# A change to a kernel

A Trainium2 kernel in raw Bass. Each change is traced through the code before it is run; then its result is given, and at the end why.

## The inputs

The reference program's inputs, by name, type and shape:

~~~text
x: float32 [8, 512, 32, 32]
L0_conv_Wq: float32 [512, 512]
L0_conv_bq: float32 [512]
L0_conv_Wk: float32 [512, 512]
L0_conv_bk: float32 [512]
L0_conv_Wv: float32 [512, 512]
L0_conv_bv: float32 [512]
L1_conv_weight: float32 [512, 512, 3, 3]
L1_conv_bias: float32 [512]
L1_conv_mask_weight: float32 [512]
L1_conv_filter: float32 [512, 1]
~~~

## The kernel

This version passes the check below. Parts that the changes do not touch are left out, as marked.

~~~python
from contextlib import ExitStack
import numpy as np
import concourse.bass as bass
from concourse import mybir
F32 = mybir.dt.float32
F16 = mybir.dt.float16
I32 = mybir.dt.int32
ALU = mybir.AluOpType
ACT = mybir.ActivationFunctionType
AX = mybir.AxisListType
P = 128
B, C, HW = 8, 512, 32
S = HW * HW
NC = C // P
HALF = 512
# ... lines 16 to 21 left out
HPI = S // TOK
HPH = HALF // TOK
# ... lines 24 to 35 left out
PAIRS = B // 2
# ... lines 37 to 41 left out
NPOS = 6
U_AT = (0, 2, 3, 4, 5, 1)
# ... lines 44 to 61 left out
def ring_items(u, nxt, prev, v_units, stat):
    first = sum(MAX_QUOTA[:u])
    tiles = [("max", first + k) for k in range(MAX_QUOTA[u])] if nxt else []
    at = {"a": tiles[0:1], "b": tiles[1:2], "c": tiles[2:]}
    at["d"] = [("value", u // 2)] if v_units and u % 2 else []
    if u in stat:
        at["d"].append(("stat", stat.index(u)))
    if prev and u == 2:
        at["d"].append(("den", 0))
    if prev == "direct":
        at["d"] = [x for x in at["d"] if x[0] != "den"]
    return at
# ... lines 74 to 98 left out
def build(nc, x, wqT, wkT, wvT, chan, bv, wcu, const, out):
    x_img = x.rearrange("b (c p) s -> b p c s", p=P)
    out_img = out.rearrange("b (c p) s -> b p c s", p=P)
    x1 = nc.dram_tensor("x1_scratch", (B, C, S), F32, kind="Internal").ap()
    u_dram = nc.dram_tensor("u_scratch", (P, NPOS * 2, UQ * UC), F16, kind="Internal").ap()
    u_unit = u_dram.rearrange("p a (q n) -> q p a n", n=UC)
    x1_pair = x1.rearrange("(g i) (c p) s -> g c p i s", p=P, i=2)
# ... lines 106 to 109 left out
    with top:
# ... lines 111 to 138 left out
        s1 = {n: sem(n) for n in (
# ... lines 140 to 142 left out
            "min_done", "min_clear", "shift_made", "shift_sent", "shift_row", "scores_full", "exp_done", "pv_done", "sum0", "sum1",
# ... lines 144 to 205 left out
        xn32 = sb(st1, "xn32", [P, HALF], F32)
# ... lines 207 to 213 left out
        for half in range(2):
            if half == 1:
                u_g = sb(st1, "u_g", [P, 3, UC], F32)
                u_t = sb(st1, "u_t", [P, 2, UC], F32)
                u_w = [sb(st1, f"u_w{n}", [P, 2, 2, UC], F16) for n in range(3)]
            own = [(val, "val", [P, HPH, C], F32), (xr, "xr", [P, NC, HALF], F32)] + [
                (v, name, [P, SEG, HALF], F16) for v, name in ((k_a, "k_a"), (q_a, "q_a"), (k_b, "k_b"), (q_b, "q_b"))]
            for v, name, shape, dt in own if half == 0 else own[2:] + own[:2]:
                v.append(sb(st1, f"{name}{half}", shape, dt))
        prob = sb(st1, "prob", [P, 8, 512], F32)
        psum_acc = sb(st1, "prob_sum", [P, 2, 2, 512], F32)
        nmax = sb(st1, "nmax", [P, SEG, 2], F32)
        nmin = sb(st1, "nmin", [P, SQ], F32)
        shift_blk = sb(st1, "shift_blk", [P, SQ], F32)
        shift = sb(st1, "shift", [SEG, TOK], F16)
        pv_sb = sb(st1, "pv_sb", [P, 512], F32)
        den_sb = sb(st1, "den_sb", [P, 512], F32)
        den_col = sb(st1, "den_col", [P, 8], F32)
        recip_col = sb(st1, "recip_col", [P, 8], F32)
        q_av, q_bv = ([v[half][:].rearrange("p (j e) t -> p e j t", e=2) for half in range(2)] for v in (q_a, q_b))
        stage = prob[:].rearrange("p (a k) n -> p a k n", a=2)
        PER_RING = HPI * (16 + 1) + 2 * HPH + 2
        def tokens(s):
            return s // HPH, slice((s % HPH) * TOK, (s % HPH + 1) * TOK)
        st1.close()
        st2 = top.enter_context(ExitStack())
        tile2 = [sb(st2, f"tile2_{n}", [P, 2, S], F32) for n in range(2)]
        r_mem = sb(st2, "r_mem", [P, K8 * RK + TJ + 1], F32)
        tab_mem = sb(st2, "tab_mem", [P, 2, K8, 4 * (TJ + 1)], F32)
        t_a = sb(st2, "t_a", [P, VN], F32)
        t_b = sb(st2, "t_b", [P, VN], F32)
        v32 = sb(st2, "v32", [P, VN], F32)
        v_ring2 = [sb(st2, "v_0", [P, 2, VN], F16)]
        u_slab = [sb(st2, f"u_slab{n}", [P, 2, NC, C], F16) for n in range(3)]
        v_ring2.append(sb(st2, "v_1", [P, 2, VN], F16))
        v_ring2.append(sb(st2, "v_2", [P, 2, VN], F16))
        u_slab.append(sb(st2, "u_slab3", [P, 2, NC, C], F16))
        v_ring2.append(sb(st2, "v_3", [P, 2, VN], F16))
        m_sum = sb(st2, "m_sum", [P, 512], F32)
        m_dif = sb(st2, "m_dif", [P, 512], F32)
        y = sb(st2, "y", [P, NC, 4, 512], F32)
# ... lines 255 to 261 stand in the diff
        r_flat = r_mem[:, 0:K8 * RK].rearrange("p (q k n) -> p k q n", k=K8, q=4)
        r_row, r_left = (r_mem[:, lo:lo + K8 * RK].rearrange("p (r w) -> p r w", w=TJ + 1) for lo in (0, TJ))
        r_blk = r_mem[:, 0:K8 * RK].rearrange("p (b n) -> p b n", n=BLK)
        QR = K8 * PW
        d_of = [r_left[:, 3 * QR - 1:4 * QR - 1, 0:TJ]] + [r_row[:, q * QR:(q + 1) * QR, 0:TJ] for q in range(4)] \
            + [r_row[:, 0:QR, 1:TJ + 1]]
        wrow, wcol = tab_mem[:, 0, :, 0:PW], tab_mem[:, 1]
        mask_v = [v[:, 0:RK].rearrange("p (q n) -> p q n", q=4) for v in (t_a, t_b)]
        def v_view(v):
            return v.rearrange("p (k h w) -> p k h w", k=K8, h=PW)
        def v_rows(v):
            return v.rearrange("p (r w) -> p r w", w=TJ)
        s2 = {n: sem(n) for n in (
            "u_loaded0", "u_loaded1", "u_loaded2", "u_loaded3", "u_used", "tile_in0", "tile_in1", "stat2_step",
            "tile_summed", "sum2_full", "sum2_free", "pad_clear", "mask_step", "tables", "r_normed", "mask_out", "mask_used",
            "relu_done", "v_step", "v_made", "v_cast", "v_split", "conv_full", "free0", "free1", "y_step",
            "final_done", "res_in0", "res_in1", "res_last0", "res_last1", "y_stored0", "y_stored1", "tile_stored0", "tile_stored1")}
        def bank_at(pos, co):
            return bank[4 * (pos % 2) + co]
        def free_sem(pos):
            return s2[f"free{pos % 2}"]
        def freed(pair, pos, co):
            return 12 * pair + 4 * (pos // 2) + co + 1
        def words(v):
            return v[:].rearrange("p u t -> p (u t)").bitcast(F32)
        block = top.enter_context(nc.Block())
        @block.sync
        def _(sp):
            for c in range(NC):
                sp.dma_start(xr[0][:, c], x_img[0][:, c, 0:HALF]).then_inc(s1[f"x_first{c}"], 16)
                sp.dma_start(xs[:, c], x_img[0][:, c, HALF:S]).then_inc(s1[f"x_first{c}"], 16)
            sp.dma_start(cst[:], const).then_inc(s_const, 16)
            sp.dma_start(prm[:], chan).then_inc(s_const, 16)
            sp.dma_start(bv_row[:], bv.partition_broadcast(P)).then_inc(s_const, 16)
            for n, (k, w) in enumerate(((1, wkT), (0, wqT), (2, wvT))):
                if n == 2:
                    sp.wait_ge(s1["w_split"], 1)
                sp.dma_start(stage[:, n % 2], w.rearrange("(c p) n -> p c n", p=P)).then_inc(s1[f"w_loaded{n % 2}"], 16)
            for c in range(NC):
# ... lines 301 to 346 left out
                    sp.wait_ge(s1["xn_hi"], 8 * img + 4)
                half = n % 2
                sp.dma_start(xs[:], x_img[img][:, :, half * HALF:(half + 1) * HALF]).then_inc(s1["x_loaded"], 16)
            def load_tile(pair, n):
                again = n >= NC
                c = (n % NC) if pair or not again else (2, 1, 0)[n - NC]
                if n < 2 and pair > 0:
                    sp.wait_ge(s2["r_normed"], K8 * (pair - 1) + 2 * (n + 3))
                summed = (0, 1, 2, 3, 0, 4, 0)[n] if pair == 0 else n - 1
                if summed > 0:
                    sp.wait_ge(s2["stat2_step"], S2_STEPS * pair + 4 * summed)
                    sp.wait_ge(s2["tile_summed"], NC * pair + summed)
                normed = 2 * (n - NC + (pair > 0))
                if again and normed > 0:
                    sp.wait_ge(s2["r_normed"], K8 * pair + normed)
                home = tile_home(pair, c, again)
                sp.dma_start(tile2[home][:], x1_pair[pair, c]).then_inc(s2[f"tile_in{home}"], 16)
            def load_slab(n):
                at, ky = U_AT[n // 3 % NPOS], n % 3
                if n >= NU:
                    m = n - NU
                    if m % 3 == 2:
                        sp.wait_ge(s2["conv_full"], NC * (m // 3 + 1))
                    else:
                        sp.wait_ge(s2["u_used"], 2 * (m // 3) + m % 3 + 1)
                sp.dma_start(u_slab[n % NU][:].rearrange("p l c n -> p l (c n)"),
                             u_dram[:, 2 * at:2 * at + 2, ky * NC * C:(ky + 1) * NC * C]).then_inc(s2[f"u_loaded{n % NU}"], 16)
            def slot(img, s, prev=True, nxt=True, more=True, ahead=True):
                t = img * 2 + s // HPH
                r = s % HPH
                unit = len(UNIT_SLOTS) * img + (UNIT_SLOTS.index(s) if s in UNIT_SLOTS else 0)
                if s - 1 in UNIT_SLOTS:
                    k = UNIT_SLOTS.index(s - 1)
                    store_unit(len(UNIT_SLOTS) * img + k, 2)
                    if more or k < len(UNIT_SLOTS) - 1:
                        load_unit(len(UNIT_SLOTS) * img + k + 1)
                if s == 3 and more and ahead:
                    load_x(img + 1, 3)
                if s == 3 and more and not ahead:
# ... lines 386 to 393 stand in the diff
                    sp.wait_ge(s1["xn_hi"], 8 * B)
                    load_tile(0, 2)
                if s == 2 and not more:
                    sp.wait_ge(s1["qk_out"], 1 + 16 * B)
# ... lines 398 to 403 stand in the diff
                    move_qk(1, t + 1, 1 - s // HPH)
                if r == 1 and (s < HPH or more):
                    sp.wait_ge(s1["x1_stored"], 16 + 16 * t)
                    if s < HPH:
                        src = x_img[img][:, :, HALF:S]
                    else:
                        src = x_img[img + 1][:, :, 0:HALF]
                    sp.dma_start(xr[1 - s // HPH][:], src).then_inc(s1[f"xr_loaded{1 - s // HPH}"], 16)
                if prev:
                    send_sums(img * HPI + s - 1)
                if s == 0 and ahead:
                    load_x(img + 1, 1)
                if s == 1 and more:
                    load_x(img + 1, 2)
                if s in UNIT_SLOTS:
                    store_unit(unit, 0)
                if nxt:
                    send_shift(img * HPI + s + 1, (s + 1) % HPI)
                if s in UNIT_SLOTS:
                    store_unit(unit, 1)
                if s == 0 and not ahead:
                    load_tile(0, 3)
                if s == 3 and not more:
                    load_tile(0, 5)
                if s == 5 and more and not ahead:
                    sp.wait_ge(s2["stat2_step"], 8)
                    sp.wait_ge(s2["tile_summed"], 2)
                    load_x(img + 1, 3)
                if r == 0 and prev:
                    if s == 0:
                        store_x1(t - 1, img - 1, 1)
                    else:
                        store_x1(t - 1, img, 0)
            sp.sem_inc(s1["x1_stored"], 16)
            for n in range(3):
                sp.sem_inc(s1[f"u_out{n}"], 16)
            sp.wait_ge(s1["kb_clear"], 6)
            move_qk(0, 0, 0, first=True)
            move_qk(1, 0, 0, first=True)
            load_unit(0)
            load_x(1, 0)
            send_shift(0, 0)
            slot(0, 0, prev=False)
            with sp.Fori(0, B - 2) as i:
                for s in range(1, HPI):
                    slot(i, s)
                slot(i + 1, 0)
            for s in range(1, HPI):
                slot(B - 2, s, ahead=False)
            slot(B - 1, 0, ahead=False)
            for s in range(1, HPI):
                slot(B - 1, s, nxt=s < HPI - 1, more=False)
            for n in range(3):
                sp.wait_ge(s1[f"u_out{n}"], 16 + 16 * UQ)
            for n in range(3):
                load_slab(n)
            send_sums(B * HPI - 1)
            store_x1(2 * B - 1, B - 1, 1)
            sp.wait_ge(s1["scores_full"], 16 * B * HPI)
            sp.wait_ge(s1["x1_stored"], 16 + 16 * 2 * B)
            def load_res(pair, co):
                if pair == PAIRS - 1 and co >= 2:
                    sp.wait_ge(s2["r_normed"], K8 * pair + 2 * (co + 1))
# ... lines 467 to 472 stand in the diff
            def store_out(pair, co):
                sp.wait_ge(s2["final_done"], NC * pair + co + 1)
                if pair == PAIRS - 1 and co >= 2:
                    sp.dma_start(out_pair[pair, co], tile2[co % 2][:]).then_inc(s2[f"tile_stored{co % 2}"], 16)
                else:
                    sp.dma_start(out_pair[pair, co], res[co % 2][:]).then_inc(s2[f"y_stored{co % 2}"], 16)
            for pair in range(PAIRS):
                for pos in range(NPOS):
                    for ky in range(3):
                        n = 3 * (NPOS * pair + pos) + ky + 3
                        if n < 3 * NPOS * PAIRS:
                            load_slab(n)
                        at = (pos, ky)
                        if pair > 0 and at == (0, 0):
                            store_out(pair - 1, 0)
                            store_out(pair - 1, 1)
                        if pair > 0 and at == (0, 1):
                            load_res(pair - 1, 2)
                            load_res(pair - 1, 3)
                        if pair > 0 and at == (1, 0):
                            store_out(pair - 1, 2)
                            store_out(pair - 1, 3)
                        if at == (4, 0):
                            load_res(pair, 0)
                            load_res(pair, 1)
# ... lines 498 to 507 stand in the diff
                            if at == (2, 2):
                                load_tile(pair + 1, 4)
                                load_tile(pair + 1, 5)
            for co in range(NC):
                store_out(PAIRS - 1, co)
            for b in range(2):
                sp.wait_ge(s2[f"y_stored{b}"], 16 * (2 * PAIRS - 1))
                sp.wait_ge(s2[f"tile_stored{b}"], 16)
        @block.tensor
        def _(pe):
            ring = Count(PER_RING)
            def take():
                b, ago = bank_turn(ring.n, PER_RING)
                if ring.n >= ago:
                    pe.wait_ge(s1["ring_free"], ring.value() + 3 - ago)
                dst = v_ring[b]
                ring.n += 1
                return dst
            def stat_item(img, k):
                dst = take()
                pe.wait_ge(s_stat, img * STAT_STEPS + (STAT_AGG, STAT_DEV)[k])
                statistics_sum(pe, dst, k, NC).then_inc(s1["ring_full"], 1)
            def first_pair_stat(k):
                dst = take()
                pe.wait_ge(s2["stat2_step"], (S2_AGG, S2_DEV)[k])
                statistics_sum(pe, dst, k, K8).then_inc(s1["ring_full"], 1)
            def project_qk(t, half, which, j, first=False):
                w = 1 - which
                if not first:
                    pe.wait_ge(s1["xn_split"], 2 + 4 * (t + 1))
                dst = qk_bank
                if first:
                    dst = (qk_bank, pv_bank)[j % 2]
                    if which + j > 0:
                        pe.wait_ge(s1["qk_out"], 4 * which + j)
                else:
                    pe.wait_ge(s1["qk_out"], 8 * t + 4 * which + j + 1)
                steps = [(a, b, c) for c in range(NC) for a, b in
                         ((w_hi, xn_hi), (w_hi, xn_lo), (w_lo, xn_hi))]
# ... lines 547 to 598 left out
            def weigh(h, s, kc):
# ... lines 600 to 602 left out
                for e in range(2):
                    pe.wait_ge(s1["exp_done"], 4 + 16 * h + 2 * kc + e + 1)
                    pe.matmul(pv_bank[e * D:(e + 1) * D, :], val[s // HPH][:, s % HPH, kc * D:(kc + 1) * D],
                              prob[:, (2 * kc + e) % 8], start=(kc == 0),
                              stop=(kc == SEG - 1)).then_inc(s1["pv_done"], 1)
# ... lines 608 to 612 left out
            def slot(img, s, prev=True, nxt=True, more=True):
                h = img * HPI + s
                t = img * 2 + s // HPH
                r = s % HPH
                proj = r < 3 and (s < HPH or more)
                for u in range(UNITS):
                    items = ring_items(u, nxt, "direct" if den_direct(s - 1, more) else prev, proj and r == 2,
                                       stat_units(s, more))
                    def run(place):
                        for kind, a in items[place]:
                            if kind == "max":
                                max_tile((s + 1) % HPI, a)
                            elif kind == "value":
                                project_value(t + 1, 1 - s // HPH, a)
                            elif kind == "stat":
                                if more:
                                    stat_item(img + 1, a)
                                else:
                                    first_pair_stat(a)
                            else:
                                den_item(h - 1, (s - 1) % 2)
                    if u == 0 and nxt and r == 3:
                        pe.wait_ge(s1["qk_moved"], 192 * (t + 2))
                    run("a")
                    scores(h, s, u, 0)
                    run("b")
                    if u == 0:
                        pe.wait_ge(s1["shift_row"], 16 * (h + 1))
                    scores(h, s, u, 1)
                    run("c")
                    if proj and r < 2 and u % 2 and (prev or s):
                        project_qk(t + 1, 1 - s // HPH, r, u // 2)
                    run("d")
                    if u == 0 and prev:
                        weigh_pair(h - 1, (s - 1) % HPI, SEG // 2 - 1, den_direct(s - 1, more))
                    if u >= 2 and u % 2 == 0:
                        weigh_pair(h, s, u // 2 - 1, den_direct(s, more))
            pe.sem_inc(s1["pv_done"], 8)
# ... lines 651 to 665 left out
            slot(0, 0, prev=False)
            with pe.Fori(0, B - 2) as i:
                ring.loop(i)
                for s in range(1, HPI):
                    slot(i, s)
                slot(i + 1, 0)
            ring.done(B - 2)
            for s in range(1, HPI):
                slot(B - 2, s)
            slot(B - 1, 0)
            for s in range(1, HPI):
                slot(B - 1, s, nxt=s < HPI - 1, more=False)
            weigh_pair(B * HPI - 1, HPI - 1, SEG // 2 - 1, True)
            def group_sum(pair, k):
                pe.wait_ge(s2["stat2_step"], S2_STEPS * pair + (S2_AGG, S2_DEV)[k])
# ... lines 681 to 692 left out
            def bank_wait(pair, pos, co):
# ... lines 694 to 696 left out
                if co == NC - 1 and pos in (2, 3) and pair < PAIRS - 1:
# ... lines 698 to 702 left out
            for pair in range(PAIRS):
                for pos in range(NPOS):
                    g = NPOS * pair + pos
                    last = g == NPOS * PAIRS - 1
                    pe.wait_ge(s2["v_split"], g + 1)
                    for ky in range(3):
# ... lines 709 to 719 left out
                        if pair < PAIRS - 1 and (pos, ky) in ((1, 1), (2, 0)):
# ... lines 721 to 727 left out
        def _(act):
            def normed(img, half, c, first=False):
                k = 4 * half + c
                act.wait_ge(s_stat, (img + 1) * STAT_STEPS)
                dst = xn32
# ... lines 733 to 756 left out
            def exp_tile(h, s, u, e, added=True):
                act.wait_ge(s1["scores_full"], 16 * h + 2 * u + e + 1)
                act.wait_ge(s1["pv_done"], 16 * h + 2 * u + e + 1)
# ... lines 760 to 770 left out
            def evacuate_pv(h):
                act.wait_ge(s1["pv_done"], 8 + 16 * (h + 1))
                act.wait_ge(s1["o_done"], h + 1)
                act.activation(pv_sb[:], pv_bank[:], ACT.Copy).then_inc(s1["pv_out"], 1)
            def unit_first(q):
                act.wait_ge(s1["u_in"], 16 * q + 16)
                act.activation(u_g[:], u_g[:], ACT.Copy, scale=WSCALE).then_inc(s1["u_act"], 1)
                act.wait_ge(s1["u_out0"], 16 * q + 16)
                act.wait_ge(s1["u_act"], 6 * q + 1)
                act.activation(u_w[0][:, :, 0], u_g[:, 0:2], ACT.Copy).then_inc(s1["u_act"], 1)
            def unit_second(q):
                act.wait_ge(s1["u_out1"], 16 * q + 16)
                act.wait_ge(s1["u_pool"], 9 + 9 * q + 4)
                act.activation(u_w[1][:, :, 0], u_t[:], ACT.Copy).then_inc(s1["u_act"], 1)
                act.activation(u_g[:, 2], u_g[:, 2], ACT.Copy, scale=2.0).then_inc(s1["u_act"], 1)
                act.activation(u_g[:, 1], u_g[:, 1], ACT.Copy, scale=4.0).then_inc(s1["u_act"], 1)
            def unit_third(q):
                act.wait_ge(s1["u_out2"], 16 * q + 16)
                act.wait_ge(s1["u_pool"], 9 + 9 * q + 8)
                act.activation(u_w[2][:, :, 0], u_t[:], ACT.Copy).then_inc(s1["u_act"], 1)
            def norm_tile(pair, n):
                c, i = n // 2, n % 2
                home = tile_home(pair, c, True)
                act.wait_ge(s2[f"tile_in{home}"], 16 * tile_loads(pair, c, True))
                act.activation(r_k[:, n, :, 1:HW + 1, 0:TJ].rearrange("p q h w -> p h w q"),
                               tile2[home][:, i].rearrange("p (h w q) -> p h w q", h=HW, q=4),
                               ACT.Identity, bias=nbias[:, n:n + 1], scale=rstd[:, n:n + 1])\
                    .then_inc(s2["r_normed"], 1)
            def relu(pair, n):
                act.wait_ge(s2["mask_used"], K8 * pair + n + 1)
                v = r_flat[:, norm_order(pair)[n]]
                act.activation(v, v, ACT.Relu).then_inc(s2["relu_done"], 1)
            def cast_v(g):
                act.wait_ge(s2["v_made"], g + 1)
                if g >= NV:
                    act.wait_ge(s2["conv_full"], NC * (g - NV + 1))
                act.activation(v_ring2[g % NV][:, 0], v32[:], ACT.Copy).then_inc(s2["v_cast"], 1)
            def evacuate_first(pair, pos, co):
                g = NPOS * pair + pos
                act.wait_ge(s2["conv_full"], NC * g + co + 1)
                if pair > 0:
# ... lines 812 to 818 stand in the diff
                for u in range(UNITS):
                    added = not den_direct(s - 1 + u // 4, more)
                    exp_tile(h, s, u, 0, added)
# ... lines 822 to 827 stand in the diff
                        qk_evacuate(t + 1, r, u // 2)
                    if s in (2, 6) and more and u % 2:
                        normed(img + 1, s // HPH, u // 2)
                    if s in UNIT_SLOTS:
                        q = len(UNIT_SLOTS) * img + UNIT_SLOTS.index(s)
                        if u == 2:
                            unit_first(q)
                        if u == 4:
                            unit_second(q)
                        if u == 6:
                            unit_third(q)
                    if not more:
                        if (s, u) == TAIL_NORM[0]:
                            act.wait_ge(s2["stat2_step"], S2_STEPS)
                            act.wait_ge(s2["pad_clear"], 3)
                        if (s, u) in TAIL_NORM:
                            norm_tile(0, norm_order(0)[TAIL_NORM.index((s, u))])
                        for n in range(K8):
                            if TAIL_RELU[n] == (s, u):
                                relu(0, n)
                        if s == 7 and u == 0:
                            act.wait_ge(s1["x1_stored"], 16 + 16 * (2 * B - 1))
                            cast_v(0)
                        if s == 7 and u == 5:
                            for n in range(3):
                                act.wait_ge(s1[f"u_out{n}"], 16 + 16 * UQ)
                            cast_v(1)
            act.sem_inc(s1["exp_done"], 4)
            act.sem_inc(s1["qk_out"], 1)
            act.sem_inc(s1["pv_out"], 1)
            act.wait_ge(s1["kb_clear"], 4)
            act.activation(mwf[D:P], q_b[0][D:P, 0, 0:NC], ACT.Identity)
            act.wait_ge(s1["w_loaded0"], 16)
            act.activation(w_hi[:, 1].rearrange("p c n -> p (c n)"), stage[:, 0].rearrange("p c n -> p (c n)"),
                           ACT.Copy, scale=WSCALE).then_inc(s1["w_hi_done"], 1)
            act.wait_ge(s_const, 48)
            for c in range(NC):
                normed(0, 0, c, first=True)
            for which in range(2):
                for j in range(NC):
                    qk_evacuate(0, which, j, first=True)
            for c in range(NC):
                normed(0, 1, c, first=True)
            for j in range(NC):
                qk_evacuate(1, 0, j)
            gather_shift(0, first=True)
            slot(0, 0, prev=False)
            with act.Fori(0, B - 2) as i:
                for s in range(1, HPI):
# ... lines 877 to 883 stand in the diff
            evacuate_pv(B * HPI - 1)
            act.wait_ge(s1["x1_stored"], 16 + 16 * 2 * B)
            cast_v(2)
            for pair in range(PAIRS):
                more = pair < PAIRS - 1
                g = NPOS * pair
                cast_v(g + 3)
                for co in range(NC):
                    evacuate_first(pair, 0, co)
                cast_v(g + 4)
                for co in range(NC):
                    evacuate_first(pair, 1, co)
                cast_v(g + 5)
                if more:
                    act.wait_ge(s2["stat2_step"], S2_STEPS * (pair + 2))
                    act.wait_ge(s2["v_made"], g + 6)
                    for n in norm_order(pair + 1):
                        norm_tile(pair + 1, n)
                for co in range(NC):
                    evacuate_first(pair, 3, co)
                if more:
                    for n in range(K8):
                        relu(pair + 1, n)
                    for n in range(3):
                        cast_v(g + 6 + n)
        @block.gpsimd
        def _(pool):
            def add_tile(h, s, kc):
                pool.wait_ge(s1["exp_done"], 4 + 16 * h + 2 * kc + 2)
                acc = psum_acc[:, s % 2, 1]
                pool.wait_ge(s1["sum1"], 7 + 7 * h + kc - 1)
                in0 = prob[:, 1] if kc == 1 else acc
                nc.gpsimd.tensor_tensor(acc, in0, prob[:, (2 * kc + 1) % 8], ALU.add).then_inc(s1["sum1"], 1)
            def divide(h):
                pool.wait_ge(s1["pv_out"], 1 + h + 1)
                pool.wait_ge(s1["recip_in"], 32 * (h + 1))
                nc.gpsimd.tensor_tensor(den_sb[:], pv_sb[:], den_sb[:], ALU.mult).then_inc(s1["o_done"], 1)
            def residual(h, s):
                half, tok = tokens(s)
# ... lines 923 to 960 left out
            def slot(img, s, prev=True, more=True):
                h = img * HPI + s
                for u in range(UNITS):
                    if not more:
                        if (s, u) in TAIL_MASK_OUT:
                            mask_tile(0, TAIL_MASK_OUT.index((s, u)))
                    if u == 0 and prev and not den_direct(s - 1, more):
                        add_tile(h - 1, (s - 1) % HPI, SEG - 1)
                    if not more:
                        if s == 3 and u == 0:
                            pool.wait_ge(s1["qk_moved"], 192 * 2 * B)
                            pool.wait_ge(s1["value_out"], B * HPI)
                            pool.wait_ge(s2["mask_step"], 6 * NC + 2)
                            nc.gpsimd.memset(r_row[:, :, TJ:TJ + 1], 0.0).then_inc(s2["pad_clear"], 1)
                            nc.gpsimd.memset(r_blk[:, :, 0:TJ], 0.0).then_inc(s2["pad_clear"], 1)
                            nc.gpsimd.memset(r_blk[:, :, BLK - TJ - 1:BLK - 1], 0.0).then_inc(s2["pad_clear"], 1)
                    if u >= 2 and not den_direct(s, more):
                        add_tile(h, s, u - 1)
                    if u == 6 and prev:
                        divide(h - 1)
                    if u == 7 and prev:
                        if s % HPH == 1:
                            pool.wait_ge(s1[f"xr_loaded{s // HPH}"], 16 * (img + 1))
                        residual(h - 1, (s - 1) % HPI)
                    if s in UNIT_SLOTS:
                        q = len(UNIT_SLOTS) * img + UNIT_SLOTS.index(s)
                        if u == 3:
                            unit_first(q)
                        if u == 5:
                            unit_second(q)
                        if u == 7:
                            unit_third(q)
                    if s == 1 and u == 6 and more:
                        root(s_stat, (img + 2) * STAT_STEPS, NC)
                    if s == 2 and u == 6 and not more:
                        root(s2["stat2_step"], S2_STEPS, K8)
# ... lines 997 to 1009 left out
            slot(0, 0, prev=False)
            with pool.Fori(0, B - 2) as i:
                for s in range(1, HPI):
                    slot(i, s)
                slot(i + 1, 0)
            for s in range(1, HPI):
                slot(B - 2, s)
            slot(B - 1, 0)
            for s in range(1, HPI):
                slot(B - 1, s, more=False)
            divide(B * HPI - 1)
            residual(B * HPI - 1, HPI - 1)
            for pair in range(1, PAIRS):
                root(s2["stat2_step"], S2_STEPS * (pair + 1), K8)
# ... lines 1024 to 1026 left out
        def _(dve):
# ... lines 1028 to 1036 left out
            moments2, aggregate2, centre2, finish2 = statistics(dve, s2["stat2_step"], step2, K8)
            def split_norm(img, half, c, first=False):
                src = psum_acc[:, c // 2, c % 2] if first else xn32[:]
# ... lines 1040 to 1085 left out
            def invert_sums(h):
                dve.wait_ge(s1["den_in"], 64 * (h + 1))
                dve.wait_ge(s1["resid_done"], h + 1)
                dve.reciprocal(recip_col[:], den_col[:]).then_inc(s1["recip_done"], 1)
# ... lines 1090 to 1103 left out
            def tile_moments(pair, c, i):
                home = tile_home(pair, c, False)
                dve.wait_ge(s2[f"tile_in{home}"], 16 * tile_loads(pair, c, False))
                for half in range(2):
                    moments2(2 * c + i, half, tile2[home][:, i, half * HALF:(half + 1) * HALF])
            def row_sums(pair, c):
                raw, _ = raw_sums(pair, c)
                chain(dve.tensor_reduce(raw[:, 0], tile2[tile_home(pair, c, False)][:].rearrange("p i (h w) -> p i h w", w=HW), AX.X, ALU.add))
            def column_sums(pair, c, i):
                raw, _ = raw_sums(pair, c)
                chain(dve.tensor_reduce(raw[:, 1, i], tile2[tile_home(pair, c, False)][:, i].rearrange("p (h w) -> p w h", w=HW), AX.X, ALU.add))
            def weigh_sums(pair, c):
                raw, raw_w = raw_sums(pair, c)
                sync()
                dve.sem_inc(s2["tile_summed"], 1)
                own = slice(2 * c, 2 * c + 2)
                chain(dve.tensor_tensor(raw_w, raw, cst[:, C_ROWI + 1:C_ROWI + 1 + HW].unsqueeze(1).unsqueeze(1)
                                        .broadcast_to([P, 2, 2, HW]), ALU.mult))
                chain(dve.tensor_reduce(mxy[:, 2, own], raw[:, 0], AX.X, ALU.add))
                sync()
                chain(dve.tensor_reduce(mxy[:, 0:2, own], raw_w, AX.X, ALU.add))
            def tile_sums(pair, c):
                row_sums(pair, c)
                for i in range(2):
                    column_sums(pair, c, i)
                weigh_sums(pair, c)
# ... lines 1130 to 1136 left out
            def centres(pair):
                dve.wait_ge(s2["stat2_step"], S2_STEPS * (pair + 1))
# ... lines 1139 to 1257 left out
            def prepare_last(co):
                own = (res, tile2)[co // 2][co % 2]
                v = own[:].rearrange("p i (n k) -> p (i n) k", k=4)
                if co < 2:
                    dve.wait_ge(s2[f"res_in{co}"], 16 * (2 * PAIRS - 1))
# ... lines 1263 to 1268 left out
            def finish_last(co):
                own = (res, tile2)[co // 2][co % 2]
                v = own[:].rearrange("p i (n k) -> p (i n) k", k=4)[:, :, 3]
                dve.wait_ge(s2["conv_full"], NC * (NPOS * PAIRS - 1) + co + 1)
                y_sync()
                add_m(v, bank_at(NPOS - 1, co)[:], 1.0 / WSCALE, v).then_inc(s2["final_done"], 1)
            def final(pair, co):
                v = res[co % 2][:].rearrange("p i (n k) -> p (i n) k", k=4)
# ... lines 1277 to 1281 left out
            def slot(img, s, prev=True, nxt=True, more=True, ahead=True):
# ... lines 1283 to 1286 left out
                for u in range(UNITS):
                    if s == 1 and u == 3 and more:
                        aggregate()
                    items = ring_items(u, nxt, "direct" if den_direct(s - 1, more) else prev, proj and r == 2,
                                       stat_units(s, more))
                    for place in "abcd":
# ... lines 1293 to 1297 left out
                        if place == "d" and u == 0 and prev and not den_direct(s - 1, more):
# ... lines 1299 to 1303 left out
                        if place == "d" and u in (1, 2) and (s == 0 and ahead or s == 1 and more):
# ... lines 1305 to 1320 left out
                    if s < HPH or more:
                        if r == 0 and u in (2, 4, 6) and (prev or s):
# ... lines 1323 to 1330 left out
                    if u == 4 and prev:
                        invert_sums(h - 1)
                    if not more or s == 0 and not ahead:
                        tail(s, u)
                    if s in (4, 5) and more and not ahead:
                        tail(s - HPI, u)
            def tail(s, u):
                if (s, u) in TAIL_TILE:
# ... lines 1339 to 1343 left out
                    else:
                        tile_moments(0, c, int(part[5]))
# ... lines 1346 to 1381 left out
            dve.wait_ge(s_const, 48)
            stat_item(0, 0)
            stat_item(0, 1)
            for n, k in enumerate((1, 0, 2)):
                if n:
                    dve.wait_ge(s1[f"w_loaded{n % 2}"], 16 * (n // 2 + 1))
                hi, lo = (t_[:, k].rearrange("p c n -> p (c n)") for t_ in (w_hi, w_lo))
                src = stage[:, n % 2].rearrange("p c n -> p (c n)")
                if n:
                    dve.tensor_scalar(hi, src, WSCALE, None, ALU.mult).then_inc(s1["w_hi_done"], 1)
                dve.wait_ge(s1["w_hi_done"], n + 1)
                dve.scalar_tensor_tensor(out=lo, in0=src, scalar=WSCALE, in1=hi,
                                         op0=ALU.mult, op1=ALU.subtract).then_inc(s1["w_split"], 1)
                if n == 0:
                    for c in range(NC):
                        split_norm(0, 0, c, first=True)
                if n == 1:
                    split_qk(0, 0, 0)
            for n in range(1, 2 * NC):
                split_qk(0, n // NC, n % NC)
            for g in range(HPH):
                split_norm(0, 1, g, first=True)
                value_item(g, 0, g)
            for m in range(16):
                max_item(0, m, first=True)
                if m in (6, 10, 14):
                    split_qk(1, 0, m // 4 - 1)
            slot(0, 0, prev=False)
            with dve.Fori(0, B - 2) as i:
                ring.loop(i)
                step.loop(i)
                for s in range(1, HPI):
                    slot(i, s)
                slot(i + 1, 0)
            ring.done(B - 2)
            step.done(B - 2)
            for s in range(1, HPI):
                slot(B - 2, s, ahead=False)
            slot(B - 1, 0, ahead=False)
# ... lines 1421 to 1427 stand in the diff
                if pair > 0:
                    for co in range(NC):
                        evacuate(pair - 1, 5, co)
                        if co < 2:
# ... lines 1432 to 1442 stand in the diff
                    tile_sums(pair + 1, 1)
                if pair > 0:
                    final(pair - 1, 2)
                    final(pair - 1, 3)
                make_v(pair, 4)
                if more:
                    for c in (2, 3):
                        for i in range(2):
                            tile_moments(pair + 1, c, i)
                    aggregate2()
                split_v(pair, 4)
                make_v(pair, 5)
                if more:
                    group_sum(pair + 1, 0)
                    group_sum(pair + 1, 1)
                split_v(pair, 5)
                if more:
                    tile_sums(pair + 1, 2)
                    tile_sums(pair + 1, 3)
                for co in range(NC):
                    evacuate(pair, 2, co)
                if more:
                    centres(pair + 1)
                    make_tables(pair + 1)
                    for n in range(K8):
                        mask_tile(pair + 1, n)
                    make_v(pair + 1, 0)
                for co in range(NC):
                    evacuate(pair, 4, co)
                    if co == 0 and more:
                        split_v(pair + 1, 0)
                        make_v(pair + 1, 1)
                if more:
                    split_v(pair + 1, 1)
                    make_v(pair + 1, 2)
            for co in range(NC):
                prepare_last(co)
            for co in range(NC):
                finish_last(co)
# ... lines 1482 to 1521 left out
~~~

## The check

Each version is built for the chip and then run in the instruction-level simulator with its race detector on. The run must end, and the outputs must be finite and agree with the reference within bounds. A version can fail by a data race, a semaphore race, a deadlock, NaN or inf, wrong values, a read of memory that it has not written, or a refusal by the build. The simulator fills memory that was never written with NaN and refuses most reads of bytes that still belong to an earlier tile. The race detector takes semaphore waits and drains, with what follows from them, as order. Queue order serves between TensorE's matmuls and transposes, except in the row-tile case below; on another engine it does not order a compute instruction's write after an earlier compute instruction's read, whatever the distance. It also counts as data races, when nothing orders them, two engines on one PSUM bank and 32-partition quadrant, reads included; two matmuls from different row tiles of one tiling mode into one bank and quadrant; and two Pool instructions in which different Q7 cores both read or both write the same 16 partitions, the cores being counted from each operand's start partition. A wait on an engine's compute instruction covers its earlier compute instructions. Most reads of SBUF or PSUM bytes last written under another tensor's name are refused, padding included.

## Change 1, to the kernel above

~~~diff
--- before.py
+++ after.py
@@ -255,7 +255,7 @@
         res = [sb(st2, f"res{n}", [P, 2, S], F32) for n in range(2)]
         raw2 = sb(st2, "raw2", [P, 512], F32)
         def raw_sums(pair, c):
-            own = raw2[:] if pair else xn32[:]
+            own = xn32[:] if pair == 0 else res[0][:, 0, 0:512] if pair == 1 and c < 2 else raw2[:]
             return (own[:, k * 4 * HW:(k + 1) * 4 * HW].rearrange("p (a i n) -> p a i n", a=2, i=2) for k in range(2))
         NV, NU = len(v_ring2), len(u_slab)
         r_k = r_mem[:, 0:K8 * RK].rearrange("p (q k h w) -> p k q h w", k=K8, q=4, h=PW)
@@ -386,8 +386,6 @@
                     sp.wait_ge(s1["xn_hi"], 8 * (B - 1) + 4)
                     sp.wait_ge(s1["x1_stored"], 16 + 16 * 4)
                     load_tile(0, 0)
-                if s == 5 and more and not ahead:
-                    load_tile(0, 1)
                 if s == 7 and more and ahead:
                     load_x(img + 2, 0)
                 if s == 7 and more and not ahead:
@@ -398,6 +396,9 @@
                     load_tile(0, 4)
                 if s == 4 and not more:
                     load_tile(0, 6)
+                if s == 6 and not more:
+                    load_tile(1, 0)
+                    load_tile(1, 1)
                 if r == 1 and (s < HPH or more):
                     move_qk(0, t + 1, 1 - s // HPH)
                 if r == 2 and (s < HPH or more):
@@ -467,6 +468,8 @@
                     sp.dma_start(tile2[co % 2][:], x1_pair[pair, co]).then_inc(s2[f"res_last{co % 2}"], 16)
                     return
                 uses = 2 * pair + co // 2
+                if uses == 0 and co == 0:
+                    sp.wait_ge(s2["tile_summed"], NC + 3)
                 if uses > 0:
                     sp.wait_ge(s2[f"y_stored{co % 2}"], 16 * uses)
                 sp.dma_start(res[co % 2][:], x1_pair[pair, co]).then_inc(s2[f"res_in{co % 2}"], 16)
@@ -498,10 +501,9 @@
                             if pair == PAIRS - 1:
                                 load_res(pair, 2)
                                 load_res(pair, 3)
-                        if pair == 0 and at == (0, 0) or 0 < pair + 1 < PAIRS - 1 and at == (5, 1):
-                            nxt = 1 if at == (0, 0) else pair + 2
-                            load_tile(nxt, 0)
-                            load_tile(nxt, 1)
+                        if pair < PAIRS - 2 and at == (5, 1):
+                            load_tile(pair + 2, 0)
+                            load_tile(pair + 2, 1)
                         if pair < PAIRS - 1:
                             if at in ((0, 1), (0, 2)):
                                 load_tile(pair + 1, 1 + ky)
@@ -812,7 +814,7 @@
                     act.wait_ge(s2["final_done"], NC * (pair - 1) + co + 1)
                 act.activation(y[:, co, pos], bank_at(pos, co)[:], ACT.Copy,
                                scale=(1.0 / 1024, -1.0 / 1536, 0.0, 1.0 / 6144)[pos]).then_inc(free_sem(pos), 1)
-            def slot(img, s, prev=True, nxt=True, more=True):
+            def slot(img, s, prev=True, nxt=True, more=True, ahead=True):
                 h = img * HPI + s
                 t = img * 2 + s // HPH
                 r = s % HPH
@@ -822,6 +824,10 @@
                     if nxt and u == UNITS - 2:
                         gather_shift(h + 1)
                     exp_tile(h, s, u, 1, added)
+                    if s == 5 and u == 0 and more and not ahead:
+                        act.wait_ge(s2["stat2_step"], 4)
+                        act.wait_ge(s2["tile_summed"], 1)
+                        act.dma_start(tile2[0][:], x1_pair[0, 1]).then_inc(s2["tile_in0"], 16)
                     if u == 0 and prev:
                         evacuate_pv(h - 1)
                     if r < 2 and u % 2 and (s < HPH or more) and (prev or s):
@@ -877,7 +883,7 @@
                     slot(i, s)
                 slot(i + 1, 0)
             for s in range(1, HPI):
-                slot(B - 2, s)
+                slot(B - 2, s, ahead=False)
             slot(B - 1, 0)
             for s in range(1, HPI):
                 slot(B - 1, s, nxt=s < HPI - 1, more=False)
@@ -1421,7 +1427,13 @@
             for s in range(1, HPI):
                 slot(B - 1, s, nxt=s < HPI - 1, more=False)
             den_from_bank(B * HPI - 1)
-            invert_sums(B * HPI - 1)
+            dve.wait_ge(s1["pv_done"], 8 + 16 * B * HPI)
+            for c in range(2):
+                for i in range(2):
+                    tile_moments(1, c, i)
+                if c == 0:
+                    invert_sums(B * HPI - 1)
+                tile_sums(1, c)
             split_v(0, 2)
             for pair in range(PAIRS):
                 more = pair < PAIRS - 1
@@ -1432,11 +1444,11 @@
                             final(pair - 1, co)
                     split_v(pair, 2)
                 make_v(pair, 3)
-                if more:
+                if more and pair > 0:
                     for i in range(2):
                         tile_moments(pair + 1, 0, i)
                 split_v(pair, 3)
-                if more:
+                if more and pair > 0:
                     tile_sums(pair + 1, 0)
                     for i in range(2):
                         tile_moments(pair + 1, 1, i)
~~~

### Trace

1. The diff, hunk by hunk.
 - `raw_sums`: pair 1 with c < 2 uses `res[0][:, 0, 0:512]`. Pair 0 keeps `xn32` and the others keep `raw2`.
 - SP slot: `load_tile(0, 1)` at s == 5 of image B-2 goes.
 - SP slot 6 of the last image: `load_tile(1, 0)` and `load_tile(1, 1)` are added.
 - `load_res`: the first use of `res[0]` waits for `tile_summed` >= NC+3 = 7.
 - SP conv loop: the pair-1 loads at (0, 0) go. The (5, 1) loads are kept under `pair < PAIRS - 2`.
 - ACT slot: gains `ahead`. At s == 5, u == 0 of image B-2 it waits on `stat2_step` 4 and `tile_summed` 1, then issues a DMA into `tile2[0]` on `tile_in0`.
 - ACT's image B-2 loop passes `ahead=False`.
 - DVE tail: a `pv_done` wait, then moments and sums of pair 1, tiles 0 and 1, with `invert_sums` between.
 - DVE conv loop: the same work is guarded by `pair > 0`.

2. The ACT DMA. The removed `load_tile(0, 1)` had n = 1, summed = 1 and normed = 2*(1-4) < 0, so its waits were `stat2_step` >= 4 and `tile_summed` >= 1. Both are repeated on ACT. Is home 0 right? `tile_home` is left out, but the old wait for tile 0's sums implies reuse of tile 0's home. Home 1 is not yet free. `tile_in0` agrees.

3. Is the DMA's DRAM source ordered? `load_tile(0, 0)` waits for `x1_stored` >= 16 + 16*4 on SP. DVE waits for its `tile_in0`, then raises `tile_summed`, on which ACT waits. The stores of images 0 and 1 are therefore covered transitively. DVE's reads of `tile2[0]` are covered by four moments steps and by the `sync()` before `dve.sem_inc(s2["tile_summed"], 1)`.

4. Can two queues on `tile_in0` meet one wait? The first 16 have arrived before ACT issues, because `tile_summed` 1 follows DVE's wait for 16. The next load, `load_tile(0, 2)`, has summed = 2 and waits for `tile_summed` 2, which needs `tile_in0` at 32. The Trainium skill's DMA page warns about two in-flight DMAs sharing one semaphore; here only one is in flight at a time.

5. Can ACT block for ever at (5, 0)? It needs tile 0's sums. DVE runs `tail(s - HPI, u)` in slots 4 and 5, and tile 0 is loaded in slot 3. `TAIL_TILE` is left out. The old SP load stood before `send_sums` in slot 5, so tile 0's sums already had to finish before slot 5's `invert_sums` at u == 4. Tile 1 must also be summed during slots 4 and 5 for SP's `tile_summed` 2 wait at the end of SP's slot 5. The printed lines show no cycle.

6. Early loads of pair 1. n = 0 waits for `r_normed` >= 2*3 = 6, and n = 1 for 8. They stand before `send_sums` and `send_shift(7)` in SP slot 6. Is a cycle possible? It would need a `TAIL_NORM` entry beyond what SP has enabled, for example in ACT slot 7. `cast_v(0)` at (7, 0) needs `v_made`, whose input is normed, masked and rectified for all eight tiles. All norms therefore precede slot 7 by a margin that holds the relus and `make_v`. The exact entries are not printed. ACT's slot 6 uses a shift already sent in SP slot 5.

7. Are those loads safe for memory? The waits match the last norm of each home: loads n = 3 and 5 share one, and 4 and 6 the other, with normed 2 for n = 5 and 4 for n = 6. Thresholds 6 and 8 release them in that order. Images 2 and 3 in `x1` were stored long before. The load order on each `tile_in` is unchanged, so the `tile_loads` counts stand.

8. The (5, 1) condition. Old: 0 < pair+1 < 3, so pairs 0 and 1 loaded pairs 2 and 3. New: pair < 2, the same pairs. In the DVE loop, `tile_sums(pair + 1, 1)` sits under the guarded block, so pair 1 is not summed twice.

9. Scratch in `res[0]`. Which stage-1 bytes lie there? Full offsets cannot be formed. Counting from the ends, `res[0]` starts 8192 + 8192 + 2048 = 18432 bytes before the end of stage 2. Stage 1's last buffers are den and recip columns, `den_sb` and `pv_sb` (about 4 KiB), small tiles, `psum_acc` 8192 and `prob` 16384. With similar ends, the scratch lies in `prob`, while `raw2` lies over the still-live `pv_sb`.

10. Is `prob` dead then? The last PE reads are covered by `pv_done` >= 8 + 16*B*HPI: the preset is 8 and there are 16 per slot. Direct denominator matmuls precede `den_from_bank`'s result. Pool's earlier `add_tile` reads come before ACT overwrites those rows for the last slot, whose `exp_done` PE consumes. `psum_acc`, if touched instead, feeds earlier sums only. The final residual uses `xr`, `pv_sb` and `den_sb`, which lie outside this span if the ends are close.

11. Is the scratch released before the residual load? SP's DMA into `res[0]` at (4, 0) waits for 7. The increment NC+2 comes before the weighted reads of tile 1. Does 7 cover them? It comes from tile 2's `weigh_sums`, after another `sync()` on DVE, and tile 2 uses `raw2`. That closes it. The load then writes all of `res[0]` under the same name.

12. Does waiting for 7 at (4, 0) hang? DVE raises it after `split_v(0, 5)`. The v ring needs conv of position 1 (g - NV + 1 = 2). Slabs up to n = 15 are issued before the wait, enough for positions 0 to 4. Tiles 2 and 3 load at (0, 1) and (0, 2). There is no cycle.

13. Shapes and the DVE order. The slice [P, 512] gives two 128-element views, as before; rows and columns are written before `raw_w` reads them. `mxy` of pair 0 was consumed by `centres(0)` and the tables, before the masks and relus. Pair 1's moments come after pair 0's S2_STEPS, in the same step order. `invert_sums` waits for `den_in`, fed by SP's `send_sums`, which does not depend on the new DVE work.

14. Weighing. No printed line leads to a failure. The riskiest access is DVE's scratch in `res[0]` over stage-1 bytes, closed by `dve.wait_ge(s1["pv_done"], 8 + 16 * B * HPI)` on one side and `sp.wait_ge(s2["tile_summed"], NC + 3)` on the other. Residual doubt rests on unseen offsets and tail schedules. The forecast is a pass.

Verdict before the run: it passes the check (chance of passing: 73 in 100).

### Result

The version passed the check. It also gave the right result on a Trainium2 chip.

## Why change 1 passed

A near version failed with a data race:

~~~text
RaceCondition: Single-core race (core 0)
WRITE(res0) without proper synchronization with prior op READ(res0) which is DVE instruction #2233, but this WRITE is only synchronized with DVE instructions through #2232. The current op is SDMA packets on HWDGE queue of SP (qSPDynamicHW) engines 0,1,2,3,4,5,6,7,8,9,10,11,12,13,14,15 (#933 on engine 0).
Prior Instruction I-17074 : DVE TensorTensor out=[dt.float32@res0_set+128:[[2048, 128], [1, 128]]] in=[dt.float32@res0_set:[[2048, 128], [1, 128]], dt.float32@cst_set+321:[[460, 128], [0, 2], [0, 2], [1, 32]]] op=AluOpType.mult  update:S[mask_step]++1
[cut]
~~~

From that version to this one:

~~~diff
--- before.py
+++ after.py
@@ -256,5 +256,5 @@
         raw2 = sb(st2, "raw2", [P, 512], F32)
         def raw_sums(pair, c):
-            own = (xn32[:], res[0][:, 0, 0:512])[pair] if pair < 2 else raw2[:]
+            own = xn32[:] if pair == 0 else res[0][:, 0, 0:512] if pair == 1 and c < 2 else raw2[:]
             return (own[:, k * 4 * HW:(k + 1) * 4 * HW].rearrange("p (a i n) -> p a i n", a=2, i=2) for k in range(2))
         NV, NU = len(v_ring2), len(u_slab)
@@ -469,4 +469,6 @@
                     return
                 uses = 2 * pair + co // 2
+                if uses == 0 and co == 0:
+                    sp.wait_ge(s2["tile_summed"], NC + 3)
                 if uses > 0:
                     sp.wait_ge(s2[f"y_stored{co % 2}"], 16 * uses)
~~~

The riskiest access is pair 1's sum scratch in `res[0]`, because SP's residual load at (4, 0) of pair 0 overwrites it. The near version's message names a DVE `TensorTensor` multiply reading `res0`, #2233. SP's write was ordered only through #2232.

That multiply is `weigh_sums`' `raw_w` product, which stands after `dve.sem_inc(s2["tile_summed"], 1)`. A tile's own increment therefore never covers its weighing. In that version all four tiles of pair 1 used `res[0]`. At (2, 2) SP had already passed `load_tile(1, 5)`, whose wait is `tile_summed` >= 4 + 4 = 8, tile 3's increment. So #2233 is likely tile 3's product; the message gives no tile number.

Here `pair == 1 and c < 2` sends tiles 2 and 3 to `raw2`. The last scratch use of `res[0]` is tile 1's weighing, which precedes tile 2's `sync()` and increment 7 on DVE. `sp.wait_ge(s2["tile_summed"], NC + 3)` states that order, though the earlier wait for 8 already implies it, so the `raw_sums` line does the real work. The version with only one of the two hunks was not run.

The rule, from the task's check and the code: a wait covers an engine's compute instructions up to the increment, if that stands on a compute instruction or, as here, right behind a `sync()`; it does not cover those after it.

The trace in hindsight. The forecast was right. Step 11 decided it: it saw that an increment precedes its own tile's weighted reads, and that tile 2's increment, 7, covers tile 1. Steps 11 and 14 omit that `load_tile(1, 5)` at (2, 2) already waits for 8, so the named wait is not the only cover.

Steps 2 and 7 lean on the left-out `tile_home`, steps 5 and 6 on unprinted tail tables, and step 9 guesses "similar ends" for the two stages; step 10 builds on that. The pass settles that the simulator found no hang or race in those places. It does not confirm the guessed offsets. The chip run gave the right result.

To carry over. When a live buffer is borrowed as scratch and released by a counter, check which reads stand after each increment: here the increment came before the tile's own weighing, so the release had to come from a later tile's increment.
